# A change to a kernel

A Trainium2 kernel in raw Bass. Each change is traced through the code before it is run; then its result is given, and at the end why.

## The inputs

From the reference program:

~~~python
kernel_name = 'mk_perceiver_d1_seqx_r2_a6c956'
~~~

The reference program's inputs, by name, type and shape:

~~~text
x: float32 [8, 64, 512]
ctx_1024: float32 [8, 1601, 512]
L0_xattn_Wq: float32 [512, 512]
L0_xattn_bq: float32 [512]
L0_xattn_Wk: float32 [512, 512]
L0_xattn_bk: float32 [512]
L0_xattn_Wv: float32 [512, 512]
L0_xattn_bv: float32 [512]
L0_xattn_ln_gamma: float32 [512]
L0_xattn_ln_beta: float32 [512]
L0_attn_q_weight: float32 [512, 16, 32]
L0_attn_v_weight: float32 [512, 16, 32]
L0_attn_out_w: float32 [512, 512]
L0_attn_out_b: float32 [512]
L0_ffn_w_q: float32 [512, 512]
L0_ffn_w_k: float32 [512, 512]
L0_ffn_w_gate: float32 [512, 64]
L0_ffn_value_experts: float32 [8, 8, 512, 64]
L0_ffn_output_experts: float32 [8, 8, 64, 512]
~~~

## The kernel

This version passes the check below. Parts that the changes do not touch are left out, as marked.

~~~python
from contextlib import ExitStack
from math import sqrt
import concourse.bass as bass
from concourse import mybir
F32 = mybir.dt.float32
F32R = mybir.dt.float32r
BF16 = mybir.dt.bfloat16
ALU = mybir.AluOpType
ACT = mybir.ActivationFunctionType
AX_X = mybir.AxisListType.X
P = 128
MASKED = -1e30
LN_EPS = 1e-5
def perceiver_block(nc, a, out):
    B, S, D = a["x"].shape
    T = a["ctx_1024"].shape[1]
    N = B * S
    KC = D // P
    NT = N // P
# ... lines 20 to 23 left out
    H1 = 16
    D1 = D // H1
    H2 = 8
    D2 = D // H2
    NE = 8
    NG = S // 16
    INV1 = 1.0 / sqrt(D1)
# ... lines 31 to 34 left out
    with ExitStack() as ctx:
        def sb(name, shape, dt=F32):
            return ctx.enter_context(nc.sbuf_tensor(name, shape, dt))
        def sem(name):
            return ctx.enter_context(nc.semaphore(name))
        raw = sb("raw", [P, NSLOT, D])
        hi = sb("hi", [P, NSLOT, D], F32R)
        lo = sb("lo", [P, NSLOT, D], F32R)
        xres = sb("xres", [P, NT, D])
        xn = sb("xn", [P, NT, D])
        qT = sb("qT", [P, KC, N])
        g32 = sb("g32", [P, KC, D])
        mb = sb("mb", [P, KC, D])
        wk = sb("wk", [P, KC, D])
        kv = sb("kv", [P, B, D])
        sx = sb("sx", [P, B, D])
        wvh = sb("wvh", [P, KC, D], F32R)
        wvl = sb("wvl", [P, KC, D], F32R)
        gh = sb("gh", [P, KC, D], F32R)
        gl = sb("gl", [P, KC, D], F32R)
        par = sb("par", [P, 3, D])
        psum_tmp = sb("psum_tmp", [P, D])
        bq = sb("bq", [P, KC])
# ... lines 58 to 67 stand in the diff
        hm4 = sb("hm4", [64, 4])
        which = sb("which", [64, 16])
# ... lines 70 to 76 stand in the diff
        vareps = sb("vareps", [P, NT])
        rstd = sb("rstd", [P, NT])
        negmax = sb("negmax", [P, 2, 4])
# ... lines 80 to 85 left out
        wv_raw = sx[:, 4:8, :]
        z = sx[:, 0:4, :]
        tmp = raw[:, 9:11, :]
        wg_raw = raw[:, 8, :].rearrange("p (k n) -> p k n", n=P)
# ... lines 90 to 96 stand in the diff
        gate_rep = [wk, g32]
        o_buf = [mb, qT]
        gm_rows = nc.dram_tensor("gm_rows", [H2 * NE, N], F32).ap()
        ering = sxf[:, 2112:2112 + 2 * D].rearrange("p (r n) -> p r n", r=2)
        gateT = sxf[:, 3136:3136 + N]
        gsc = raw[:, 11, :].rearrange("p (r n) -> p r n", r=2)
        gates = gsc[:, 0, :]
        gsel = gsc[:, 1, :]
# ... lines 105 to 114 stand in the diff
        first_hi, first_lo = sem("first_hi"), sem("first_lo")
        ld_bk, ld_bv, ld_wv2, ld_wg = (sem(s) for s in ("ld_bk", "ld_bv", "ld_wv2", "ld_wg"))
        ld_w = [sem("ld_w0"), sem("ld_w1")]
        consts, bfconst = sem("consts"), sem("bfconst")
        c_mm, c_done, ld_bq = sem("c_mm"), sem("c_done"), sem("ld_bq")
        s_stats, s_aggr, s_var, s_rstd, s_norm = (
            [sem(f"{s}{n}") for n in range(4)] for s in ("s_stats", "s_aggr", "s_var", "s_rstd", "s_norm"))
        xT_mm, xT_hi, xT_lo = sem("xT_mm"), sem("xT_hi"), sem("xT_lo")
        w_hi, w_lo = sem("w_hi"), sem("w_lo")
        q_mm, q_done = sem("q_mm"), sem("q_done")
        ctx_hi, ctx_lo, ctx_sum, sum_out = (sem(s) for s in ("ctx_hi", "ctx_lo", "ctx_sum", "sum_out"))
        gram_mm, cr_act, cr_dve, g_up, mir_mm, g_add, gt_mm, gh_done, gl_done = (
            sem(s) for s in ("gram_mm", "cr_act", "cr_dve", "g_up", "mir_mm", "g_add", "gt_mm", "gh_done", "gl_done"))
        m_mm, m_done, kv_mm, kv_done = (sem(s) for s in ("m_mm", "m_done", "kv_mm", "kv_done"))
        half_ones, s_mm, srow_done, sT_mm, s_done, r_mm, pick_done = (
            sem(s) for s in ("half_ones", "s_mm", "srow_done", "sT_mm", "s_done", "r_mm", "pick_done"))
        bk_near, rk_near, rv_sum, right_near, rb_done, r2_mm, r2_done = (
# ... lines 132 to 140 stand in the diff
        k_done, wg_hi_done, wg_lo_done, gl_mm, gT_done, gl2_mm, ge_done, g_step, gm_done = (
            sem(s) for s in ("k_done", "wg_hi_done", "wg_lo_done", "gl_mm", "gT_done", "gl2_mm", "ge_done", "g_step", "gm_done"))
        gmT_mm, gmT_done, gm_stored = (sem(s) for s in ("gmT_mm", "gmT_done", "gm_stored"))
        ld_rep = [sem("ld_rep0"), sem("ld_rep1")]
        ones64_done = sem("ones64_done")
        v_zero, v_mm, v_gated, v_added = (sem(s) for s in ("v_zero", "v_mm", "v_gated", "v_added"))
        den_mm, rden_done, rr_done, num_mm, oT_done = (sem(s) for s in ("den_mm", "rden_done", "rr_done", "num_mm", "oT_done"))
        o_mul, o_hi, o_lo, out_mm, fin, st_out = (sem(s) for s in ("o_mul", "o_hi", "o_lo", "out_mm", "fin", "st_out"))
        block = ctx.enter_context(nc.Block())
        W_Q1, W_OUT, W_Q2, W_K2, W_VE, W_OE = 0, 1, 2, 3, 4, 4 + NE
# ... lines 151 to 153 left out
        def half(h):
            return slice(4 * h, 4 * h + 4)
        def parts(e):
            return NT * (e + 1) if e < 2 else 2 * NT + e - 1
        def of_tile(i):
            return slice(i * P, (i + 1) * P)
        def num_tile(i):
            return bank[i][:, :].rearrange("p (k n) -> p k n", n=P)
        def chunk(c):
            return (slice(ROWS * c, ROWS * c + ROWS), P) if c < CH else (slice(CH * ROWS, CH * ROWS + 1), REM)
# ... lines 164 to 168 left out
            return t[:, P:16 * P].rearrange("p (m n) -> p m n", m=3)[:, :, 2 * P:4 * P]
        def xT_bank(n, k):
            return (6 + k % 2, (1, 2, 4, 5)[k], k)[n]
# ... lines 172 to 178 stand in the diff
            return bank[(1, 2, 4, 5)[g]]
        def att_bank(i):
            return bank[(5, 0, 3, 7)[i]]
        def head_block(t, c, j):
            return t[D1 * j:D1 * j + D1, D1 * c:D1 * c + D1]
        def by_head_of(t):
            return t.rearrange("p (c j d) -> p c j d", j=4, d=D1)
        def spread_heads(t):
            return t[:, 0:P].rearrange("p (c d) -> p c d", d=D1).unsqueeze(2).broadcast_to([P, KC, 4, D1])
        near_heads = headmask[:, :].rearrange("p (j d) -> p j d", d=D1).unsqueeze(1).broadcast_to([P, KC, 4, D1])
        def right_of(b):
            return raw[0:64, 4 + b, :] if b < B - 1 else psum_tmp[0:64, :]
        def by_tile(t):
            return t.rearrange("p (c j d) -> p c j d", j=4, d=D1)
        def near4(rows):
# ... lines 194 to 208 stand in the diff
            return pe.matmul(dst, wl, xh, start=False, stop=last)
        @block.sync
        def _(sp):
# ... lines 212 to 225 left out
            sp.dma_start(mb[:, :, :], blocks(a["WqT"])).then_inc(ld_wq, 16)
            sp.dma_start(kv[:, 0:4, :], blocks(a["qw"])).then_inc(ld_qv, 16)
            sp.dma_start(kv[:, 4:8, :], blocks(a["vw"])).then_inc(ld_qv, 16)
# ... lines 229 to 244 left out
            sp.dma_start(left[0:32, :], a["bk"].rearrange("(o d) -> o d", o=1).broadcast_to([32, D])).then_inc(ld_bk, 16)
            sp.dma_start(right, a["bv"].rearrange("(o d) -> o d", o=1).broadcast_to([64, D])).then_inc(ld_bv, 16)
# ... lines 247 to 256 left out
            sp.dma_start(raw[:, half(0), :], blocks(a["wq2"])).then_inc(ld_w[0], 16)
            sp.wait_ge(w_lo, 4)
            sp.dma_start(raw[:, half(1), :], blocks(a["wk2"])).then_inc(ld_w[1], 16)
            def load_expert(name, e, before):
                sp.wait_ge(w_lo, before)
                sp.dma_start(raw[:, half(e % 2), :], blocks(a[name][e])).then_inc(ld_w[e % 2], 16)
            def load_gates(e):
                rows = gm_rows.rearrange("(k hh e) n -> hh e k n", hh=2, e=NE)
                for hh in range(2):
                    sp.dma_start(gate_rep[e % 2][hh * D2:(hh + 1) * D2, :, :],
                                 rows[hh, e].unsqueeze(0).broadcast_to([D2, KC, N])).then_inc(ld_rep[e % 2], 16)
# ... lines 268 to 289 left out
            sp.wait_ge(st_out, 16 * NT)
        @block.gpsimd
        def _(pool):
# ... lines 293 to 322 stand in the diff
                pool.wait_ge(s_var[n], i + 1)
                pool.tensor_tensor(rstd[:, i:i + 1], vareps[:, i:i + 1], expo[:, 0:1], ALU.pow).then_inc(s_rstd[n], 1)
            def sums(b, first):
                n = 0
                for t in range(1, NSLOT):
# ... lines 328 to 339 left out
                        for i in range(NT):
                            rstd_of(0, i)
                    pool.tensor_tensor(psum_tmp[0:k, :], (raw[:, 0, :] if t == 1 else psum_tmp[0:k, :]), raw[0:k, t, :],
# ... lines 343 to 363 stand in the diff
            masks()
            with pool.Fori(1, B) as b:
                sums(b, False)
            pool.wait_ge(s_norm[0], NT)
            pool.wait_ge(ld_par, 48)
            for i in range(NT):
                pool.tensor_tensor(xres[:, i, :], xres[:, i, :], beta[:, :], ALU.add).then_inc(xb_done, 1)
# ... lines 371 to 376 left out
            def add_out_b(i):
                pool.wait_ge(s_norm[2], i + 1)
                pool.tensor_tensor(xres[:, i, :], xres[:, i, :], out_b[:, :], ALU.add).then_inc(ob_done, 1)
# ... lines 380 to 382 left out
            rstd_of(2, 3)
            add_out_b(3)
            pool.wait_ge(kv_mm, B)
# ... lines 386 to 392 stand in the diff
                for i in range(NT):
                    pool.wait_ge(v_gated, e * NT + i + 1)
                    v = vals[:, i, :, :]
                    pool.tensor_tensor(v, v, tmp[:, i % 2, :].rearrange("p (h k) -> p h k", k=D2), ALU.add).then_inc(v_added, 1)
# ... lines 397 to 399 left out
        def _(act):
            def xT_high(n, ks=range(KC)):
                for k in ks:
                    act.wait_ge(xT_mm, KC * (n + n // 2) + k + 1)
                    act.activation(gh[:, k, :], bank[xT_bank(n, k)][:, :], ACT.Copy).then_inc(xT_hi, 1)
            def ctx_high(b, c, first):
# ... lines 406 to 409 left out
                act.activation(hi[0:k, r, :], raw[0:k, r, :], ACT.Copy).then_inc(ctx_hi, 1)
            def first_high(c, t):
# ... lines 412 to 416 left out
                act.activation(hi[:, r, :], raw[:, r, :], ACT.Copy).then_inc(first_hi if t < ROWS - 1 else ctx_hi, 1)
            def cross_rows(b):
# ... lines 419 to 421 left out
                for m in range(2):
                    act.activation(cross[:, m, :], bank[3 + m][:, :], ACT.Copy).then_inc(cr_act, 1)
                if isinstance(b, int) and b == B - 1:
                    act.wait_ge(s_mm, 1)
                    act.activation(srow, bank[7][:, :], ACT.Copy).then_inc(srow_done, 1)
# ... lines 427 to 485 left out
            def w_high(n, slot, count):
                act.wait_ge(ld_w[slot], 16 * count)
                act.activation(hi[:, half(slot), :], raw[:, half(slot), :], ACT.Copy).then_inc(w_hi, 1)
            m_copy(B - 2, (0,))
            act.wait_ge(sT_mm, 1)
            act.activation(scol[:, :, :].rearrange("p k (b r) -> p k b r", r=4),
                           bank[7][:, :].rearrange("p (k b r) -> p k b r", k=KC, b=B)[:, :, :, 0:4], ACT.Copy).then_inc(s_done, 1)
            m_copy(B - 2, (1,))
            w_high(W_Q1, 0, 1)
            m_copy(B - 2, (2,))
            def right_part(b):
                act.wait_ge(right_near, 1)
                act.activation(right_of(b), right, ACT.Copy, scale=batch_of[:, b:b + 1]).then_inc(rb_done, 1)
# ... lines 499 to 505 left out
            def xT_pair_high(n, h):
                for k in range(KC):
                    act.wait_ge(xT_mm, pair_base(n, h) + k + 1)
                    act.activation(gh[:, k, pair(h)], bank[xT_bank(n, k)][:, pair(h)], ACT.Copy).then_inc(xT_hi, 1)
# ... lines 510 to 559 stand in the diff
                if u >= 2:
                    act.wait_ge(eT_mm, u - 1)
                for s in range(4):
                    act.activation(ering[:, u % 2, s * P:(s + 1) * P], bank[u % 2][:, s * P:(s + 1) * P], ACT.Exp,
                                   bias=negmax[:, u % 2, s:s + 1], scale=1.0).then_inc(e_done, 1)
            act.wait_ge(ld_wg, 16)
            act.wait_ge(wg_hi_done, 1)
            act.activation(wg_hi, wg_raw, ACT.Copy).then_inc(wg_hi_done, 1)
            xT_pair_high(2, 0)
            act.wait_ge(op_mm, NT)
            w_high(W_K2, 1, 2)
            xT_pair_high(2, 1)
            for k in range(KC):
                act.wait_ge(q_mm, 2 * KC + k + 1)
                act.activation(qT[:, k, :], q2_bank(k)[:, :], ACT.Copy, scale=SCALE2).then_inc(q_done, 1)
            w_high(W_VE, 0, 3)
            act.wait_ge(gl_mm, 1)
            act.activation(gateT[0:H2 * NE, :], bank[0][0:H2 * NE, :], ACT.Copy).then_inc(gT_done, 1)
            act.wait_ge(gl2_mm, 1)
            act.activation(gates, bank[1][:, 0:NT * H2 * NE], ACT.Exp, scale=-1.0).then_inc(ge_done, 1)
            act.wait_ge(q_mm, 4 * KC)
            w_high(W_VE + 1, 1, 3)
            def expert_high(w, used):
                act.wait_ge(ld_w[w % 2], 16 * (3 + w // 2))
                act.wait_ge(used[0], used[1])
                act.activation(hi[:, half(w % 2), :], raw[:, half(w % 2), :], ACT.Copy).then_inc(w_hi, 1)
            for e in range(NE):
# ... lines 587 to 591 left out
                if e == 0:
                    act.wait_ge(gmT_mm, 1)
                    act.activation(gmT, bank[2][0:H2 * NE, :], ACT.Copy).then_inc(gmT_done, 1)
            def o_high(e, i):
                act.wait_ge(o_mul, NT * e + i + 1)
                act.activation((wvh, gh)[e][:, :, of_tile(i)], o_buf[e][:, :, of_tile(i)], ACT.Copy).then_inc(o_hi, 1)
# ... lines 598 to 604 left out
            for e in range(2, NE):
                expert_high(NE + e, (out_mm, e - 1))
                act.wait_ge(o_mul, parts(e))
                act.activation((wvh, gh)[e % 2][:, :, :], o_buf[e % 2][:, :, :], ACT.Copy).then_inc(o_hi, 1)
        @block.tensor
        def _(pe):
            def value_query_products():
                pe.wait_ge(ld_qv, 32)
                pe.wait_ge(g_up, 2)
                for c in range(KC):
                    for k in range(KC):
                        for j in range(4):
                            cols = slice(c * P + D1 * j, c * P + D1 * j + D1)
                            mm = pe.matmul(head_block(bank[0], c, j), kv[:, k, cols], kv[:, 4 + k, cols], start=(k == 0), stop=(k == KC - 1))
                mm.then_inc(c_mm, 1)
            def transposes_2(h):
                if h:
                    pe.wait_ge(xT_lo, pair_base(2, h))
                for i in (2 * h, 2 * h + 1):
                    pe.wait_ge(s_norm[3], i + 1)
                    for k in range(KC):
                        mm = pe.transpose(bank[xT_bank(2, k)][:, i * P:(i + 1) * P], xn[:, i, k * P:(k + 1) * P], ident[:, :])
                        if i % 2:
# ... lines 628 to 634 stand in the diff
                    for i in range(NT):
                        pe.wait_ge(s_norm[0], i + 1)
                        mm = pe.transpose(bank[xT_bank(0, k)][:, i * P:(i + 1) * P], xn[:, i, k * P:(k + 1) * P], ident[:, :])
                    mm.then_inc(xT_mm, 1)
            def first_queries(part):
                if part == 0:
                    pe.wait_ge(w_lo, 1)
                for c in (2 * part, 2 * part + 1):
                    if part:
                        pe.wait_ge(q_done, c - 1)
                    for k in range(KC):
                        if c == 0:
                            pe.wait_ge(xT_lo, max(KC - 1, k + 1))
                        cols = slice(c * P, (c + 1) * P)
                        mm = three(pe, bank[6 + c % 2][:, :], wvh[:, k, cols], wvl[:, k, cols], gh[:, k, :], gl[:, k, :],
# ... lines 650 to 709 left out
            def m_part(b, m, first):
# ... lines 711 to 720 left out
                for k in range(KC):
                    rows = slice(m * P, (m + 1) * P)
# ... lines 723 to 725 left out
            def kv_part(b):
# ... lines 727 to 730 left out
                for c in range(KC):
                    for k in range(KC):
                        for j in range(4):
                            cols = slice(c * P + D1 * j, c * P + D1 * j + D1)
                            mm = pe.matmul(head_block(bank[6], c, j), wk[:, k, cols], mb[:, k, cols],
                                           start=(k == 0 and not (last and c)), stop=(k == KC - 1 and not last), skip_group_check=last)
                if last:
                    for c in range(KC):
                        for j in range(4):
                            cols = slice(c * P + D1 * j, c * P + D1 * j + D1)
# ... lines 741 to 787 left out
            def rank2(b):
# ... lines 789 to 794 left out
                for c in range(KC):
                    cols = slice(c * P, (c + 1) * P)
                    mm = pe.matmul(bank[1 + b % 2][:, cols], left[:, cols], right_of(b)[:, cols], start=True, stop=True)
                mm.then_inc(r2_mm, 1)
            def attend(i):
# ... lines 800 to 810 left out
                for c in range(KC):
                    for b in (2 * i, 2 * i + 1):
                        cols = slice(c * P, (c + 1) * P)
# ... lines 814 to 844 left out
            def project_1(n):
                for c in range(KC):
                    if n == 0:
                        pe.wait_ge(y_done, (3, 2, 0, 4)[c])
                    for k in range(KC):
                        if c == 0:
                            pe.wait_ge(xT_lo, KC + KC * n + k + 1)
                        cols = slice(c * P, (c + 1) * P)
                        mm = three(pe, q1_bank(c)[:, pair(n)], hi[:, k, cols], lo[:, k, cols], gh[:, k, pair(n)], gl[:, k, pair(n)],
# ... lines 854 to 869 left out
            for g in range(NG):
                for c in range(KC):
# ... lines 872 to 949 stand in the diff
                    pe.wait_ge(gmT_done, 1)
                else:
                    pe.wait_ge(eT_done, u - 1)
                for s in range(4):
                    mm = pe.transpose(bank[2 + u % 2][:, s * P:(s + 1) * P], ering[:, u % 2, s * P:(s + 1) * P], ident[:, :])
                mm.then_inc(eT_mm, 1)
            def out_part(i, ks):
                for k in ks:
                    pe.wait_ge(pT_lo, k + 1)
                    rows = slice(i * P, (i + 1) * P)
                    mm = three(pe, out_bank(i)[:, :], wvh[:, k, rows], wvl[:, k, rows], hi[:, 4 + k, :], lo[:, 4 + k, :],
                               k == 0, k == KC - 1)
# ... lines 962 to 980 stand in the diff
                ne = H2 * NE
                for i in range(NT):
                    mm = pe.transpose(bank[1][:, i * ne:(i + 1) * ne], gateT[0:ne, i * P:(i + 1) * P], ident[0:ne, 0:ne])
                mm.then_inc(gl2_mm, 1)
            def queries(c, h):
                if h == 0:
                    pe.wait_ge(x2_done, c + 1)
                for k in range(KC):
                    if c == 0:
                        pe.wait_ge(xT_lo, pair_base(2, h) + k + 1)
                    cols = slice(c * P, (c + 1) * P)
                    mm = three(pe, q2_bank(c)[:, pair(h)], hi[:, k, cols], lo[:, k, cols], gh[:, k, pair(h)], gl[:, k, pair(h)],
# ... lines 993 to 995 left out
            def keys(c):
                for k in range(KC):
                    cols = slice(c * P, (c + 1) * P)
# ... lines 999 to 1001 left out
            pe.wait_ge(pT_lo, KC)
# ... lines 1003 to 1021 left out
            def logits_2(i):
                rows = slice(i * P, (i + 1) * P)
# ... lines 1024 to 1030 stand in the diff
                    pe.matmul(bank[hh][:, :], identb[:, :], causal[:, :], start=True, stop=False)
                for n in range(4):
                    for hh in range(2):
                        j = slice(D2 * hh, D2 * hh + D2)
                        mm = pe.matmul(bank[hh][:, n * P:(n + 1) * P], qT[j, n, rows], mb[j, n, rows], start=False, stop=(n == 3))
                mm.then_inc(lg_mm, 1)
            def turn_gm():
                pe.wait_ge(gm_done, 1)
                ne = H2 * NE
                for i in range(NT):
                    mm = pe.transpose(bank[2][0:ne, i * P:(i + 1) * P], gm[:, i * ne:(i + 1) * ne], ident[:, :])
                mm.then_inc(gmT_mm, 1)
            def value_block(e, i):
                if e:
                    pe.wait_ge(v_gated, e * NT + i - 3)
                for k in range(KC):
                    rows = slice(i * P, (i + 1) * P)
                    mm = three(pe, bank[4 + i][:, :], gh[:, k, rows], gl[:, k, rows], hi[:, 4 * (e % 2) + k, :],
# ... lines 1049 to 1085 left out
            def output_products(e):
                pe.wait_ge(w_lo, e + (7 + NE))
                bh, bl = ((wvh, wvl), (gh, gl))[e % 2]
                for i in range(NT):
# ... lines 1090 to 1097 left out
                    for k in range(KC):
                        rows = slice(i * P, (i + 1) * P)
# ... lines 1100 to 1108 left out
        def _(dve):
# ... lines 1110 to 1153 left out
            def gl_low(b):
                dve.wait_ge(gh_done, b * 3 + 1)
                dve.tensor_tensor(lower(glf), mir[:, 0:2, :].rearrange("p m n -> p (m n)")[:, 0:6 * P].rearrange("p (m n) -> p m n", m=3),
                                  lower(ghf).bitcast(F32), ALU.subtract).then_inc(gl_done, 1)
                dve.wait_ge(g_add, b * 5 + 5)
                dve.wait_ge(gh_done, b * 3 + 3)
                dve.tensor_tensor(upper(glf, 5 * P), upper(g32f, 5 * P), upper(ghf, 5 * P).bitcast(F32), ALU.subtract).then_inc(gl_done, 1)
                dve.tensor_tensor(last_block(glf), last_block(g32f), last_block(ghf).bitcast(F32), ALU.subtract).then_inc(gl_done, 1)
            def kv_copy(b):
                dve.wait_ge(kv_mm, b + 1)
                dve.tensor_tensor(by_head_of(kv[:, b, :]), spread_heads(bank[6]), near_heads, ALU.mult).then_inc(kv_done, 1)
            def sum_copy(b):
                dve.wait_ge(ctx_sum, b * NADD + NADD)
                dve.tensor_scalar(sx[:, b, :], psum_tmp[:, :], 1.0, None, ALU.mult).then_inc(sum_out, 1)
# ... lines 1168 to 1186 left out
            dve.tensor_tensor(wvl[:, :, :], mb[:, :, :], wvh[:, :, :].bitcast(F32), ALU.subtract).then_inc(w_lo, 1)
# ... lines 1188 to 1191 left out
            g_sums(0, True)
            dve.wait_ge(ld_bq, 16)
            query_copy(0)
# ... lines 1195 to 1201 stand in the diff
            query_copy(2)
            query_copy(3)
            ctx_low(1, 2)
            dve.wait_ge(w_hi, 2)
            dve.tensor_tensor(wvl[:, :, :], wv_raw, wvh[:, :, :].bitcast(F32), ALU.subtract).then_inc(w_lo, 1)
# ... lines 1207 to 1212 stand in the diff
            dve.wait_ge(pick_done, 2)
            dve.tensor_tensor(batch_of[:, :], which[:, 0:B], which[:, B:2 * B], ALU.add).then_inc(pick_done, 1)
            cross_copy(1, False)
# ... lines 1216 to 1231 left out
            def w_low(n, slot):
                dve.wait_ge(w_hi, n + 3)
                dve.tensor_tensor(lo[:, half(slot), :], raw[:, half(slot), :], hi[:, half(slot), :].bitcast(F32),
                                  ALU.subtract).then_inc(w_lo, 1)
# ... lines 1236 to 1240 left out
            dve.tensor_tensor(by_tile(left[top, :]), by_tile(left[top, :]), near4(top), ALU.mult).then_inc(bk_near, 1)
# ... lines 1242 to 1244 left out
            dve.scalar_tensor_tensor(out=right[top, :], in0=right[top, :], scalar=float(T), in1=bank[0][top, :],
                                     op0=ALU.mult, op1=ALU.add).then_inc(rv_sum, 1)
            dve.tensor_tensor(by_tile(left[low, :]), by_tile(bank[0][low, :]), near4(low), ALU.mult).then_inc(rk_near, 1)
            dve.wait_ge(rv_sum, 1)
            dve.wait_ge(pick_done, 3)
            dve.tensor_tensor(by_tile(right), by_tile(right), near4(slice(0, 64)), ALU.mult).then_inc(right_near, 1)
# ... lines 1251 to 1256 left out
            def part1_out(i):
# ... lines 1258 to 1265 left out
                dve.scalar_tensor_tensor(out=z[:, i, :], in0=xn[:, i, :], scalar=mv[:, i, 0:1], in1=gamma[:, :],
                                         op0=ALU.subtract, op1=ALU.mult).then_inc(z_done, 1)
            def part1_residual(i):
# ... lines 1269 to 1271 left out
                dve.scalar_tensor_tensor(out=xres[:, i, :], in0=z[:, i, :], scalar=rstd[:, i:i + 1], in1=xres[:, i, :],
                                         op0=ALU.mult, op1=ALU.add).then_inc(x1_done, 1)
                dve.wait_ge(x1_done, i + 1)
                norm_front(2, i)
            def xT_pair_low(n, h, ks):
                for k in ks:
                    dve.wait_ge(xT_hi, pair_base(n, h) + k + 1)
                    dve.tensor_tensor(gl[:, k, pair(h)], bank[xT_bank(n, k)][:, pair(h)], gh[:, k, pair(h)].bitcast(F32),
                                      ALU.subtract).then_inc(xT_lo, 1)
# ... lines 1281 to 1294 left out
            xT_pair_low(1, 0, range(KC))
            kv_copy(B - 1)
            part1_out(3)
# ... lines 1298 to 1347 stand in the diff
            def unit_max(u):
                dve.wait_ge(lg_mm, u // 2 + 1)
                if u >= 2:
                    dve.wait_ge(e_done, 4 * (u - 1))
                blocks4 = bank[u % 2][:, :].rearrange("p (s n) -> p s n", n=P)
                dve.tensor_reduce(rz[:, u % 2, :], blocks4, AX_X, ALU.max).then_inc(mx_done, 1)
                dve.wait_ge(mx_done, u + 1)
                dve.tensor_scalar(negmax[:, u % 2, :], rz[:, u % 2, :], -1.0, None, ALU.mult).then_inc(nm_done, 1)
            def unit_eT(u, dst):
                dve.wait_ge(eT_mm, u + 1)
                dve.tensor_copy(dst, bank[2 + u % 2][:, :]).then_inc(eT_done, 1)
            w_low(W_Q2, 0)
            dve.wait_ge(wg_hi_done, 2)
            dve.tensor_tensor(wg_lo, wg_raw, wg_hi.bitcast(F32), ALU.subtract).then_inc(wg_lo_done, 1)
            def part2_out(i):
                dve.wait_ge(op_mm, i + 1)
                dve.wait_ge(ob_done, i + 1)
                dve.tensor_tensor(xres[:, i, :], xres[:, i, :], out_bank(i)[:, :], ALU.add).then_inc(x2_done, 1)
# ... lines 1366 to 1485 left out
def kernel(x, ctx_1024, L0_xattn_Wq, L0_xattn_bq, L0_xattn_Wk, L0_xattn_bk, L0_xattn_Wv, L0_xattn_bv,
# ... lines 1487 to 1491 left out
    D = x.shape[-1]
# ... lines 1493 to 1514 left out
~~~

## The check

Each version is built for the chip and then run in the instruction-level simulator with its race detector on. The run must end, and the outputs must be finite and agree with the reference within bounds. A version can fail by a data race, a semaphore race, a deadlock, NaN or inf, wrong values, a read of memory that it has not written, or a refusal by the build. The simulator fills memory that was never written with NaN and refuses most reads of bytes that still belong to an earlier tile.

## Change 1, to the kernel above

~~~diff
--- before.py
+++ after.py
@@ -58,10 +58,10 @@
         ident = sb("ident", [P, P])
         identb = sb("identb", [P, P], BF16)
         headmask = sb("headmask", [P, P])
-        samepos = sb("samepos", [P, P])
-        sqb = sb("sqb", [P, NG, H1])
+        samepos = sb("samepos", [P, 8])
+        rowrec = sb("rowrec", [P, KC, 4 * NG])
         causal = sb("causal", [P, 4 * P], BF16)
-        neghalf = sb("neghalf", [P, P], F32R)
+        neghalf = sb("neghalf", [P, S])
         cb = sb("cb", [P, KC, P])
         scol = sb("scol", [P, KC, 4 * B])
         halves = sb("halves", [P, 48])
@@ -70,7 +70,6 @@
         batch_of = sb("batch_of", [64, B])
         ones = sb("ones", [P, 1])
         ones64 = sb("ones64", [P, D2])
-        pick = sb("pick", [P, 35])
         expo = sb("expo", [P, NT])
         stats = sb("stats", [P, NT, 6])
         mv = sb("mv", [P, NT, 2])
@@ -90,7 +89,7 @@
         wg_hi = hi[:, 8, :].rearrange("p (k n) -> p k n", n=P)
         wg_lo = lo[:, 8, :].rearrange("p (k n) -> p k n", n=P)
         sxf = sx[:, :, :].rearrange("p b d -> p (b d)")
-        vv = sxf[:, 0:NG * D].rearrange("p (g n) -> p g n", g=NG)
+        vv = sxf[:, 0:NG * H1 * (D1 + 1)].rearrange("p (g h d) -> p g h d", g=NG, h=H1)
         vals = sxf[:, 0:NT * D].rearrange("p (i h e) -> p i h e", i=NT, h=H2)
         gmT = sxf[0:H2 * NE, 3136:3136 + N]
         rden, oT = qT, xn
@@ -105,10 +104,9 @@
         gm = sxf[:, 3648:3648 + NT * H2 * NE]
         tie = sb("tie", [P, NT * H2 * NE])
         gmax = sb("gmax", [P, NT * H2])
-        acc = ctx.enter_context(nc.psum_tensor("acc", [P, 3, 512], F32))
-        mir = ctx.enter_context(nc.psum_tensor("mir", [P, 3, 512], F32))
-        bank = [acc[:, n, :] for n in range(3)] + [mir[:, n, :] for n in range(3)] + [
-            ctx.enter_context(nc.psum_tensor(f"bank{n}", [P, 512], F32)) for n in (6, 7)]
+        ps = ctx.enter_context(nc.psum_tensor("ps", [P, 8, 512], F32))
+        acc, mir = ps[:, 0:3, :], ps[:, 3:6, :]
+        bank = [ps[:, n, :] for n in range(8)]
         ld_x, ld_qv, ld_wq, ld_wv, ld_wk, ld_par = (sem(s) for s in ("ld_x", "ld_qv", "ld_wq", "ld_wv", "ld_wk", "ld_par"))
         ld_ctx = [sem(f"ld_ctx{c}") for c in range(CH + 1)]
         ld_first = sem("ld_first")
@@ -132,9 +130,9 @@
             sem(s) for s in ("bk_near", "rk_near", "rv_sum", "right_near", "rb_done", "r2_mm", "r2_done"))
         att_mm, y_done, xb_done, z_done, x1_done, ob_done = (
             sem(s) for s in ("att_mm", "y_done", "xb_done", "z_done", "x1_done", "ob_done"))
-        qq_done, qq_hi, qq_lo, vv_mm, vv_done, ones_done = (sem(s) for s in ("qq_done", "qq_hi", "qq_lo", "vv_mm", "vv_done", "ones_done"))
-        d_mm, d_exp, d_kept, sqb_mm, sqb_done, nv_mm, sv_mm, num_out, sv_rz, rep_mm, sv_done = (
-            sem(s) for s in ("d_mm", "d_exp", "d_kept", "sqb_mm", "sqb_done", "nv_mm", "sv_mm", "num_out", "sv_rz", "rep_mm", "sv_done"))
+        qq_done, vv_mm, vv_done, samepos_done = (sem(s) for s in ("qq_done", "vv_mm", "vv_done", "samepos_done"))
+        d_mm, d_exp, d_kept, d_rec, nv_mm, nv_done, vv_ones = (
+            sem(s) for s in ("d_mm", "d_exp", "d_kept", "d_rec", "nv_mm", "nv_done", "vv_ones"))
         lg_mm, mx_done, nm_done, e_done, eT_mm, eT_done = (
             sem(s) for s in ("lg_mm", "mx_done", "nm_done", "e_done", "eT_mm", "eT_done"))
         pT_mm, pT_hi, pT_lo, op_mm, x2_done = (sem(s) for s in ("pT_mm", "pT_hi", "pT_lo", "op_mm", "x2_done"))
@@ -172,7 +170,7 @@
         def pair_base(n, h):
             return KC * (2 * n - 1) + KC * h
         def q2_bank(c):
-            return bank[(7, 6, 4, 5)[c]]
+            return bank[(6, 7, 4, 5)[c]]
         def q1_bank(c):
             return bank[(3, 0, 6, 7)[c]]
         def vv_bank(g):
@@ -194,15 +192,20 @@
             return hm4[rows, :].unsqueeze(1).unsqueeze(3).broadcast_to([rows.stop - rows.start, KC, 4, D1])
         def pair(n):
             return slice(2 * P * n, 2 * P * n + 2 * P)
-        num = bank[6]
-        def rep(c):
-            return bank[(7, 7, 4, 5)[c]]
-        def near_of(h):
-            return kv[:, h % 12, :] if h % 12 < 8 else sx[:, h % 12 - 4, :]
+        def near_heads_of(c):
+            return kv[:, 2 * c:2 * c + 2, :].rearrange("p k n -> p (k n)")
+        def num_bank(c, g):
+            return (0, 2, 4, 0)[c] + g // 2
+        def num_heads(c):
+            return ps[:, num_bank(c, 0):num_bank(c, 0) + 2, 0:8 * (D1 + 1)].rearrange("p k (h d) -> p k h d", d=D1 + 1)
+        def turn_bank(c):
+            return bank[(6, 7, 2, 3)[c]]
+        def natural(t):
+            return t.rearrange("p (t s q) -> p s t q", t=B, q=8)
+        def grouped(t):
+            return t.rearrange("p (s t q) -> p s t q", t=B, q=8)
         def out_bank(i):
-            return bank[(7, 6, 4, 5)[i]]
-        def trio(r):
-            return range(3 * r, min(3 * r + 3, H1))
+            return bank[(6, 7, 4, 5)[i]]
         def three(pe, dst, wh, wl, xh, xl, first, last):
             pe.matmul(dst, wh, xh, start=first, stop=False)
             pe.matmul(dst, wh, xl, start=False, stop=False)
@@ -293,30 +296,25 @@
             pool.memset(ident[:, :], 0.0).then_inc(consts, 1)
             pool.memset(identb[:, :], 0.0).then_inc(consts, 1)
             pool.memset(headmask[:, :], 1.0).then_inc(consts, 1)
-            pool.memset(samepos[:, :], 0.0).then_inc(consts, 1)
             pool.memset(causal[:, :], 0.0).then_inc(consts, 1)
             pool.memset(ones[:, :], 1.0).then_inc(consts, 1)
             pool.memset(halves[:, :], 0.0).then_inc(half_ones, 1)
             pool.wait_ge(half_ones, 1)
             pool.memset(halves[:, 16:32], 1.0).then_inc(half_ones, 1)
             pool.memset(ones64[:, :], 1.0).then_inc(ones64_done, 1)
-            pool.memset(pick[:, :], 0.0).then_inc(ones_done, 1)
-            pool.wait_ge(ones_done, 1)
-            pool.memset(pick[:, 3:4], 1.0).then_inc(ones_done, 1)
-            pool.memset(pick[:, 7:35], 1.0).then_inc(ones_done, 1)
             pool.memset(expo[:, :], -0.5).then_inc(consts, 1)
-            pool.memset(neghalf[:, :].bitcast(F32), -0.5).then_inc(consts, 1)
+            pool.memset(neghalf[:, :], -0.5).then_inc(consts, 1)
             tie4 = tie[:, :].rearrange("p (g e) -> p g e", e=NE)
             for e in range(NE):
                 pool.memset(tie4[:, :, e], float(NE - e)).then_inc(consts, 1)
-            pool.wait_ge(consts, 8 + NE)
+            pool.wait_ge(consts, 7 + NE)
             for m in (ident, identb):
                 pool.affine_select(out=m[:, :], in_=m[:, :], compare_op=ALU.not_equal, fill=1.0, base=0,
                                    pattern=[[-1, P]], channel_multiplier=1).then_inc(consts, 1)
             hm = headmask[:, :].rearrange("p (h d) -> p h d", d=D1)
             pool.affine_select(out=hm, in_=hm, compare_op=ALU.is_ge, fill=0.0, base=0,
                                pattern=[[-D1, 4], [0, D1]], channel_multiplier=1).then_inc(consts, 1)
-            pool.wait_ge(consts, 11 + NE)
+            pool.wait_ge(consts, 10 + NE)
             pool.affine_select(out=hm, in_=hm, compare_op=ALU.is_ge, fill=0.0, base=D1 - 1,
                                pattern=[[D1, 4], [0, D1]], channel_multiplier=-1).then_inc(consts, 1)
             def rstd_of(n, i):
@@ -343,21 +341,12 @@
                                        ALU.add).then_inc(ctx_sum, 1)
                     n += 1
             def masks():
-                pm = samepos[:, :].rearrange("p (s q) -> p s q", q=16)
-                for t in range(P // 16):
-                    for k in ((-1, 1) if t else (1,)):
-                        n = 2 * t - (1 if k < 0 else 0)
-                        if n:
-                            pool.wait_ge(bfconst, n)
-                        pool.affine_select(out=pm, in_=pm, compare_op=ALU.not_equal, fill=1.0, base=-16 * t * k,
-                                           pattern=[[0, P // 16], [-1, 16]], channel_multiplier=1).then_inc(bfconst, 1)
-                n0 = 2 * (P // 16) - 1
                 cz = causal[:, :].rearrange("p (r b j) -> p r b j", r=4, b=2)
                 pool.affine_select(out=cz[:, :, 1, :], in_=cz[:, :, 1, :], compare_op=ALU.is_ge, fill=MASKED, base=-S,
                                    pattern=[[0, 4], [-1, S]], channel_multiplier=1).then_inc(bfconst, 1)
                 pool.affine_select(out=cz[:, :, 0, :], in_=cz[:, :, 0, :], compare_op=ALU.is_ge, fill=MASKED, base=0,
                                    pattern=[[0, 4], [-1, S]], channel_multiplier=1).then_inc(bfconst, 1)
-                pool.wait_ge(bfconst, n0 + 2)
+                pool.wait_ge(bfconst, 2)
                 pool.affine_select(out=cz[:, :, 0, :], in_=cz[:, :, 0, :], compare_op=ALU.is_ge, fill=MASKED, base=S - 1,
                                    pattern=[[0, 4], [0, S]], channel_multiplier=-1).then_inc(bfconst, 1)
             sums(0, True)
@@ -386,7 +375,7 @@
             pool.memset(wg_raw[:, :, H2 * NE:P], 0.0).then_inc(wg_hi_done, 1)
             for i in range(NT):
                 rstd_of(3, i)
-            pool.wait_ge(sv_mm, KC)
+            pool.wait_ge(nv_mm, KC)
             pool.memset(vals[:, :, :, :], 0.0).then_inc(v_zero, 1)
             pool.wait_ge(v_zero, 1)
             def add_values(e):
@@ -510,50 +499,23 @@
             xT_pair_high(1, 0)
             xT_pair_high(1, 1)
             w_high(W_OUT, 1, 1)
-            def regroup(t):
-                return t.rearrange("p (g t q) -> p t g q", t=P // 16, q=16)
             for k in range(KC):
                 act.wait_ge(q_mm, KC + k + 1)
-                act.activation(regroup(qT[:, k, :]), q1_bank(k)[:, :].rearrange("p (t g q) -> p t g q", g=NG, q=16),
-                               ACT.Copy).then_inc(q_done, 1)
-                act.activation(regroup(xn[:, k, :]), q1_bank(k)[:, :].rearrange("p (t g q) -> p t g q", g=NG, q=16),
-                               ACT.Square).then_inc(qq_done, 1)
-                act.wait_ge(qq_done, k + 1)
-                act.activation(wvh[:, k, :], xn[:, k, :], ACT.Copy).then_inc(qq_hi, 1)
-            act.wait_ge(sqb_mm, 1)
-            act.activation(sqb[:, :, :], bank[3][:, 0:NG * H1].rearrange("p (g h) -> p g h", h=H1), ACT.Copy,
-                           scale=-INV1).then_inc(sqb_done, 1)
-            act.wait_ge(sqb_done, 1)
-            def nearness(h):
-                act.wait_ge(d_mm, h // 3 + 1)
-                if h >= 12:
-                    act.wait_ge(sv_mm, h // 4 - 2)
-                for g in range(NG):
-                    cols = slice(g * P, (g + 1) * P)
-                    act.activation(near_of(h)[:, cols], bank[h % 6][:, cols], ACT.Exp,
-                                   bias=sqb[:, g, h:h + 1], scale=2.0 * INV1).then_inc(d_exp, 1)
+                act.activation(grouped(qT[:, k, :]), natural(q1_bank(k)[:, :]), ACT.Copy).then_inc(q_done, 1)
+                act.activation(grouped(xn[:, k, :]), natural(q1_bank(k)[:, :]), ACT.Square).then_inc(qq_done, 1)
+            def nearness(c):
+                act.wait_ge(d_mm, c // 2 + 1)
+                act.activation(near_heads_of(c).rearrange("p (j n) -> p j n", j=4),
+                               ps[:, half(c // 2), pair(c % 2)], ACT.Exp, scale=2.0 * INV1).then_inc(d_exp, 1)
             def near_high(c):
-                act.wait_ge(sv_done, c + 1)
-                act.activation(wvh[:, c, :], mb[:, c, :], ACT.Copy).then_inc(pT_hi, 1)
-            def near_out(c):
-                act.wait_ge(nv_mm, c + 1)
-                if c >= 2:
-                    act.wait_ge(sv_done, c - 1)
-                act.activation(xn[:, c % 2, :], num[:, :], ACT.Copy).then_inc(num_out, 1)
-            for h in range(H1):
-                nearness(h)
-                if h == 6:
-                    near_out(0)
-                if h == 9:
-                    near_out(1)
-                if h == 11:
-                    near_high(0)
-                if h == 13:
-                    near_out(2)
+                act.wait_ge(pT_mm, c + 1)
+                act.activation(natural(wvh[:, c, :]), grouped(turn_bank(c)[:, :]), ACT.Copy).then_inc(pT_hi, 1)
+            for c in range(KC):
+                nearness(c)
+            near_high(0)
             near_high(1)
-            near_out(3)
+            w_high(W_Q2, 0, 2)
             near_high(2)
-            w_high(W_Q2, 0, 2)
             near_high(3)
             def exps(u):
                 act.wait_ge(nm_done, u + 1)
@@ -628,7 +590,7 @@
                             mm.then_inc(xT_mm, 1)
             def first_transposes(part):
                 if part == 0:
-                    pe.wait_ge(consts, 12 + NE)
+                    pe.wait_ge(consts, 11 + NE)
                 else:
                     pe.wait_ge(xT_lo, 2)
                 for k in (2 * part, 2 * part + 1):
@@ -872,78 +834,59 @@
                     pe.wait_ge(q_done, KC + c + 1)
                     mm = pe.matmul(vv_bank(g)[:, c * P:(c + 1) * P], qT[:, c, g * P:(g + 1) * P], cb[:, c, :], start=True, stop=True)
                 mm.then_inc(vv_mm, 1)
-            for c in range(KC):
-                pe.wait_ge(qq_done, c + 1)
+            def distances(p):
+                if p == 0:
+                    pe.wait_ge(vv_done, NG)
+                    pe.wait_ge(qq_done, KC)
+                for cg in range(2):
+                    for j in range(4):
+                        row = slice(D1 * j, D1 * j + D1)
+                        other = xn[row, 2 * p:2 * p + 2, :].rearrange("p c (g s n) -> p (c g) s n", s=2, n=S)[:, :, cg, :]
+                        pe.matmul(ps[S * cg:S * cg + S, 4 * p + j, :], neghalf[row, :], other, start=True, stop=False,
+                                  skip_group_check=True)
+                for c in range(2):
+                    for g in range(NG):
+                        for part in range(2):
+                            for cg in range(2):
+                                tok = slice(g * P + S * cg, g * P + S * cg + S)
+                                for j in range(4):
+                                    row = slice(D1 * j, D1 * j + D1)
+                                    dst = ps[S * cg:S * cg + S, 4 * p + j, c * 2 * P + g * S:c * 2 * P + g * S + S]
+                                    if part == 0:
+                                        pe.matmul(dst, xn[row, 2 * p + c, tok], neghalf[row, :], start=False, stop=False, skip_group_check=True)
+                                    else:
+                                        mm = pe.matmul(dst, qT[row, 2 * p + c, tok], qT[row, 2 * p + c, tok], start=False, stop=True,
+                                                       skip_group_check=True)
+                mm.then_inc(d_mm, 1)
+            def near_values(c):
+                pe.wait_ge(d_kept, c + 1)
+                if c == 0:
+                    pe.wait_ge(d_exp, 2)
+                    pe.wait_ge(vv_ones, 1)
+                if c == 3:
+                    pe.wait_ge(nv_done, 1)
                 for g in range(NG):
-                    mm = pe.matmul(bank[3][:, g * H1 + 4 * c:g * H1 + 4 * c + 4], xn[:, c, g * P:(g + 1) * P],
-                                   headmask[:, :].rearrange("p (h d) -> p h d", d=D1)[:, :, 0], start=True, stop=True)
-            mm.then_inc(sqb_mm, 1)
-            def distances(r):
-                if r == 0:
-                    pe.wait_ge(vv_done, NG)
-                pe.wait_ge(qq_lo, min(3 * r + 2, H1 - 1) // 4 + 1)
-                if r == 1:
-                    pe.wait_ge(sqb_done, 1)
-                if r >= 2:
-                    pe.wait_ge(d_exp, 4 * (3 * r - 3))
-                place = [(bank[h % 6], slice(D1 * (h % 4), D1 * (h % 4) + D1), h // 4) for h in trio(r)]
-                for b, row, c in place:
-                    pe.matmul(b[:, :], neghalf[row, :], wvh[row, c, :], start=True, stop=False)
-                for b, row, c in place:
-                    pe.matmul(b[:, :], neghalf[row, :], wvl[row, c, :], start=False, stop=False)
+                    for j in range(4):
+                        for cg in range(2):
+                            row = slice(S * cg, S * cg + S)
+                            col = (g % 2) * 4 + j
+                            mm = pe.matmul(bank[num_bank(c, g)][row, col * (D1 + 1):(col + 1) * (D1 + 1)],
+                                           near_heads_of(c)[row, j * 2 * P + g * S:j * 2 * P + g * S + S],
+                                           vv[row, g, 4 * c + j, :], start=True, stop=True, skip_group_check=True)
+                mm.then_inc(nv_mm, 1)
+            def turn_values(c):
+                pe.wait_ge(nv_done, c + 1)
                 for g in range(NG):
                     tok = slice(g * P, (g + 1) * P)
-                    for b, row, c in place:
-                        mm = pe.matmul(b[:, tok], qT[row, c, tok], qT[row, c, tok], start=False, stop=(g == NG - 1))
-                mm.then_inc(d_mm, 1)
-            def near_values(c):
-                if c:
-                    pe.wait_ge(num_out, c)
-                pe.wait_ge(d_kept, 4 * c + 4)
-                for g in range(NG):
-                    tok = slice(g * P, (g + 1) * P)
-                    for j in range(4):
-                        h = 4 * c + j
-                        mm = pe.matmul(num[D1 * j:D1 * j + D1, tok], vv[:, g, h * D1:(h + 1) * D1], near_of(h)[:, tok], start=True, stop=True)
-                mm.then_inc(nv_mm, 1)
-            def near_sums(c):
-                if c == 0:
-                    pe.wait_ge(ones_done, 3)
-                if c == 1:
-                    pe.wait_ge(sv_done, 1)
-                if c >= 2:
-                    pe.wait_ge(d_exp, 4 * 12)
-                for g in range(NG):
-                    tok = slice(g * P, (g + 1) * P)
-                    for j in range(4):
-                        mm = pe.matmul(rep(c)[D1 * j:D1 * j + D1, 0:P], pick[:, 3 - g:3 - g + D1], near_of(4 * c + j)[:, tok],
-                                       start=(g == 0), stop=(g == NG - 1))
-                mm.then_inc(sv_mm, 1)
-            def spread(c):
-                pe.wait_ge(sv_rz, c + 1)
-                for g in range(NG):
-                    for j in range(4):
-                        rows = slice(D1 * j, D1 * j + D1)
-                        mm = pe.matmul(rep(c)[rows, g * P:(g + 1) * P], ident[rows, D1 * j + g:D1 * j + g + 1].broadcast_to([D1, D1]),
-                                       xn[rows, 2 + c % 2, 0:P], start=True, stop=True)
-                mm.then_inc(rep_mm, 1)
+                    mm = pe.transpose(turn_bank(c)[:, tok], mb[:, c, tok], ident[:, :])
+                mm.then_inc(pT_mm, 1)
             distances(0)
             distances(1)
-            distances(2)
             near_values(0)
-            near_sums(0)
-            distances(3)
             near_values(1)
-            spread(0)
-            distances(4)
-            distances(5)
-            near_sums(1)
-            near_values(2)
-            near_sums(2)
-            spread(1)
-            spread(2)
-            near_values(3)
-            near_sums(3)
+            pe.wait_ge(d_exp, KC)
+            turn_values(0)
+            turn_values(1)
             def transpose_e(u):
                 pe.wait_ge(e_done, 4 * (u + 1))
                 if u < 2:
@@ -962,19 +905,15 @@
                 if k == KC - 1:
                     mm.then_inc(op_mm, 1)
             pe.wait_ge(w_lo, 4)
-            pe.wait_ge(sv_done, 2)
-            out_part(0, (0,))
-            spread(3)
-            out_part(0, (1,))
-            pe.wait_ge(num_out, KC)
+            near_values(2)
+            out_part(0, (0, 1))
+            near_values(3)
             out_part(1, (0, 1))
-            pe.wait_ge(sv_done, 3)
+            turn_values(2)
+            turn_values(3)
             out_part(2, (0, 1))
             for i in range(3):
-                out_part(i, (2,))
-            for i in range(3):
-                out_part(i, (KC - 1,))
-            pe.wait_ge(sv_done, KC)
+                out_part(i, (2, 3))
             out_part(3, range(KC))
             def turn_gates():
                 pe.wait_ge(gT_done, 1)
@@ -1024,7 +963,7 @@
                 if i == 0:
                     pe.wait_ge(k_done, KC)
                     pe.wait_ge(q_done, 2 * KC + 4)
-                    pe.wait_ge(bfconst, 2 * (P // 16) + 2)
+                    pe.wait_ge(bfconst, 3)
                 else:
                     pe.wait_ge(e_done, 8 * i)
                 for hh in range(2):
@@ -1195,7 +1134,7 @@
             ctx_low(1, 0)
             query_copy(1)
             dve.wait_ge(c_mm, 1)
-            dve.wait_ge(consts, 12 + NE)
+            dve.wait_ge(consts, 11 + NE)
             dve.tensor_tensor(by_head_of(cb[:, :, :].rearrange("p k n -> p (k n)")), spread_heads(bank[0]), near_heads,
                               ALU.mult).then_inc(c_done, 1)
             ctx_low(1, 1)
@@ -1207,6 +1146,7 @@
             dve.wait_ge(gh_done, 3)
             dve.tensor_tensor(gl[:, :, :], g32[:, :, :], gh[:, :, :].bitcast(F32), ALU.subtract).then_inc(gl_done, 3)
             ctx_low(1, 3)
+            dve.tensor_reduce(samepos[:, :], ident[:, :].rearrange("p (m q) -> p q m", q=8), AX_X, ALU.add).then_inc(samepos_done, 1)
             sub = ident[0:64, 0:64]
             dve.tensor_reduce(hm4[:, :], sub.rearrange("p (n j) -> p j n", j=4), AX_X, ALU.add).then_inc(pick_done, 1)
             dve.tensor_reduce(which[:, :], sub.rearrange("p (n j) -> p n j", j=4), AX_X, ALU.add).then_inc(pick_done, 1)
@@ -1298,50 +1238,38 @@
             part1_residual(3)
             norm_back(2, 3)
             xT_pair_low(1, 1, range(KC))
-            for k in range(KC):
-                dve.wait_ge(qq_hi, k + 1)
-                dve.tensor_tensor(wvl[:, k, :], xn[:, k, :], wvh[:, k, :].bitcast(F32), ALU.subtract).then_inc(qq_lo, 1)
+            dve.memset(vv[:, :, :, D1:D1 + 1], 1.0).then_inc(vv_ones, 1)
             for g in range(NG):
                 dve.wait_ge(vv_mm, g + 1)
-                dve.tensor_scalar(vv[:, g, :], vv_bank(g)[:, :], INV1, None, ALU.mult).then_inc(vv_done, 1)
+                dve.tensor_scalar(vv[:, g, :, 0:D1], vv_bank(g)[:, :].rearrange("p (h d) -> p h d", d=D1), INV1, None,
+                                  ALU.mult).then_inc(vv_done, 1)
             w_low(W_OUT, 1)
-            def keep_near(h):
-                dve.wait_ge(d_exp, 4 * (h + 1))
-                dve.wait_ge(bfconst, 2 * (P // 16) - 1)
-                e = near_of(h).rearrange("p (g n) -> p g n", n=P)
-                dve.scalar_tensor_tensor(out=e, in0=e, scalar=1.0, in1=samepos[:, :].unsqueeze(1).broadcast_to([P, NG, P]),
+            def keep_near(c):
+                dve.wait_ge(d_exp, c + 1)
+                dve.wait_ge(samepos_done, 1)
+                e = near_heads_of(c).rearrange("p (n q) -> p n q", q=8)
+                dve.scalar_tensor_tensor(out=e, in0=e, scalar=1.0, in1=samepos[:, :].unsqueeze(1).broadcast_to([P, P, 8]),
                                          op0=ALU.min, op1=ALU.mult).then_inc(d_kept, 1)
-            def near_recip(c):
-                dve.wait_ge(sv_mm, c + 1)
-                dve.reciprocal(xn[:, 2 + c % 2, 0:P], rep(c)[:, 0:P]).then_inc(sv_rz, 1)
             def near_norm(c):
-                dve.wait_ge(num_out, c + 1)
-                dve.wait_ge(rep_mm, c + 1)
-                dve.tensor_tensor(mb[:, c, :].rearrange("p (t g q) -> p g t q", g=NG, q=16),
-                                  xn[:, c % 2, :].rearrange("p (g t q) -> p g t q", g=NG, q=16),
-                                  rep(c)[:, :].rearrange("p (g t q) -> p g t q", g=NG, q=16), ALU.mult).then_inc(sv_done, 1)
+                dve.wait_ge(nv_mm, c + 1)
+                dve.reciprocal(rowrec[:, c, :].rearrange("p (k h) -> p k h", k=2), num_heads(c)[:, :, :, D1]).then_inc(d_rec, 1)
+                dve.wait_ge(d_rec, c + 1)
+                per_head = rowrec[:, c, :].rearrange("p (k h) -> p k h", k=2).unsqueeze(3).broadcast_to([P, 2, 8, D1])
+                dve.tensor_tensor(mb[:, c, :].rearrange("p (k h d) -> p k h d", k=2, d=D1), num_heads(c)[:, :, :, 0:D1], per_head,
+                                  ALU.mult).then_inc(nv_done, 1)
             def near_low(c):
                 dve.wait_ge(pT_hi, c + 1)
-                dve.tensor_tensor(wvl[:, c, :], mb[:, c, :], wvh[:, c, :].bitcast(F32), ALU.subtract).then_inc(pT_lo, 1)
-            for h in range(8):
-                keep_near(h)
-            near_recip(0)
-            keep_near(8)
+                dve.tensor_tensor(natural(wvl[:, c, :]), grouped(turn_bank(c)[:, :]), natural(wvh[:, c, :].bitcast(F32)),
+                                  ALU.subtract).then_inc(pT_lo, 1)
+            keep_near(0)
+            keep_near(1)
+            keep_near(2)
             near_norm(0)
-            keep_near(9)
-            keep_near(10)
-            keep_near(11)
-            near_recip(1)
-            keep_near(12)
-            keep_near(13)
+            near_norm(1)
+            keep_near(3)
             near_low(0)
-            near_recip(2)
-            near_norm(1)
-            keep_near(14)
-            keep_near(15)
+            near_low(1)
             near_norm(2)
-            near_recip(3)
-            near_low(1)
             near_norm(3)
             near_low(2)
             near_low(3)
~~~

### Trace

1. Hunks in order, with KC=4, NT=4, NG=4, B=8, S=64, D1=32, N=D=512.
   - `samepos` shrinks to [P,8], `rowrec` [P,4,16] is new, `neghalf` becomes F32 [P,64]; `sqb` and `pick` go.
   - `vv` becomes [P,4,16,33] in `sxf`.
   - PSUM becomes one tensor `ps` of eight banks, with `acc`, `mir` and `bank` as views.
   - Semaphores: `samepos_done`, `d_rec`, `nv_done`, `vv_ones` are new; the qq_hi, sqb, sv, rep and `ones_done` families go.
   - `q2_bank` and `out_bank` become (6,7,4,5). New helpers: `num_bank`, `turn_bank`, `natural`, `grouped`.
   - Pool: counts of `consts` and `bfconst` change; the wait before the `vals` memset becomes `nv_mm` >= 4.
   - ACT: regrouping, `nearness(c)`, `near_high(c)`. PE: `distances(p)`, `near_values`, `turn_values`, `out_part` order. DVE: `samepos` reduce, ones memset, `keep_near`, `near_norm`, `near_low`.

2. Constant counts. The memsets on `consts` are ident, identb, headmask, causal, ones, expo, neghalf: 7, plus NE. Two identities and one headmask select give 10+NE, and the last select gives 11+NE. Both printed consumers now wait for 11+NE. `bfconst` gets two selects, a wait for 2, then a third; `logits_2` waits for 3. The counts close.

3. Who writes `samepos`? The reduce of `ident` over m gives 1 where p%8 equals q. It follows DVE's own `consts` 11+NE wait, and `keep_near` waits `samepos_done`. Input [P,8,16] reduces to [P,8], as declared.

4. Layout. `natural` reads token t*64+s*8+q and `grouped` places it at s*64+t*8+q; both views are [P,8,8,8]. Each 64-token block s holds eight positions of eight batches. With s=2g+cg, block s occupies partitions 64cg..64cg+63 of `vv` group g. Row%8 and column%8 are both the position, so the small mask is right for every block.

5. Space of `vv`: 4*16*33 = 2112 columns, and `ering` starts at 2112. Does the ones memset hit live data? Columns 0..2047 are `z`, whose last reader `part1_residual(3)` is followed by `dve.wait_ge(x1_done, i + 1)`. Columns 2048..2111 are `sx[:, 4, 0:64]`. The printed users are `sum_copy` and `wv_raw`, both far earlier; DVE has since waited on later PE increments. Any other alias would be in left-out lines.

6. `distances(0)` writes banks 0-3 and `distances(1)` banks 4-7. Old contents: q1 banks 3,0,6,7 are read by ACT up to `qq_done` 4; `vv_bank` 1,2,4,5 are read by DVE up to `vv_done` 4. Both are waited at p=0.
   First matmul: j=0, cg=0 writes [0:64, bank 4p, 512] from [32,64] and a moving view [32,8,64], 512 columns; `(c g)` merges since 4*128=512. Start covers the whole bank on two quadrants, so later `start=False` products add. Middle trip c=1,g=2,cg=1,j=3: columns 256+128..447, partitions 64-127, rows 96-127. Last trip: c=1,g=3, columns 448..511. The sum is q·k - |q|²/2 - |k|²/2, scaled by 2*INV1, which replaces the former bias. Both operands are F32.

7. Do different row tiles collide? In `distances`, row tile j only goes to bank 4p+j. In `near_values`, rows 64cg write partitions 64cg of one shared bank, cg=0 beside cg=1. The Trainium skill's PSUM page quotes the vendor against different row tiles in one bank, but its measured error is for one bank × quadrant. These outputs have disjoint quadrants, and the removed `spread` used the same diagonal arrangement of 32-row tiles. A residual risk, with no shared quadrant.

8. `nearness(c)` reads banks 0-3 (c=0,1) or 4-7 (c=2,3), columns 256*(c%2); output is kv rows 2c,2c+1 as [P,4,256]. `d_mm` 1 or 2 covers the writes. All 128 partitions and 512 columns are written. Multi-bank reads by one instruction are allowed in the Trainium skill's advanced details page. The old kv readers on PE precede `d_mm`.

9. `near_values`. c=0 writes banks 0,1 and c=1 writes 2,3, after `d_exp` 2: ACT has finished with banks 0-3. c=2 writes 4,5 after `pe.wait_ge(d_exp, KC)`. c=3 reuses 0,1 after `nv_done` 1. Column slot (g%2)*4+j times 33 ends at 264. Each product has start=True with disjoint columns; clearing bits leaves data, and nothing accumulates later. Column 32 sums against ones, guarded by `vv_ones`.

10. `near_norm(c)`: reciprocal [P,2,8], wait `d_rec`, then [P,2,8,32] multiply into `mb` at g*128+j*32+d. There is one PSUM input and three free dims. Partition cg*64+row transposes to column g*128+cg*64+row, the grouped order. `near_high` and `near_low` then return natural order. The diagonal term near 1 keeps the divisor nonzero.

11. Turn banks: 6,7 after `d_exp` 4; bank 2 at `nv_done` 3 and bank 3 at `nv_done` 4, past `near_norm(1)`'s reads. DVE subtracts only after `pT_hi`, so the two readers never share bank 6, 7, 2 or 3 at once. `out_part(0)` enters bank 6 after `pT_lo` 1; its k=1 wait reaches 2 before `out_part(1)` enters bank 7. Banks 4,5 are free from `nv_done` 3. The new `q2_bank` order equals `out_bank`, so `x2_done` c+1 frees the right bank. `transposes_2` uses banks 0-3; its position is partly left out, but `pe.wait_ge(pT_lo, KC)` is printed before it.

12. Deadlock? DVE does keep 0,1,2, norm 0,1, keep 3, low 0,1, norm 2,3, low 2,3. PE does values 0,1, `d_exp` 4, turn 0,1, `w_lo` 4 (already given by `w_low(W_OUT, 1)`), values 2, out_part 0 needing `pT_lo` 2, values 3, out_part 1, turn 2,3. ACT gives nearness 0-3, high 0,1, then W_Q2, then high 2,3. DVE's low 1 precedes norm 2, and PE's values 2 needs only `d_kept` 3. No cycle; each count is reached.

13. WAR on reused buffers: `vals` is cleared after `nv_mm` 4, the last `vv` read. `hi[:, half(0)]` is overwritten after ACT saw `q_mm` 8. `mb` is written after `nv_mm`, past the PE reads in `kv_part`. SBUF use shrinks slightly.

14. No fault survives. The riskiest new access is `near_values(3)` rewriting banks 0,1, closed by `pe.wait_ge(nv_done, 1)`; next are the paired row tiles in one bank and the 3-D moving view against a 2-D output. The forecast is a pass.

Verdict before the run: it passes the check (chance of passing: 84 in 100).

### Result

The version passed the check. It also gave the right result on a Trainium2 chip.

## Why change 1 passed

A near version failed with a data race:

~~~text
PsumBankConflict: PSUM bank conflict (core 0): PE WRITE(ps) and the earlier Activation READ(ps) both use PSUM bank 0, partitions 0-31, and nothing orders them: the earlier instruction is Activation instruction #164 and engine PE is only synchronized with Activation instructions through #163.
Prior Instruction I-694 : ACT Activation wait:S[d_mm]>=1 out=[dt.float32@kv_set+1024:[[4096, 128], [1, 1024]]] in=[dt.float32@ps_set+256:[[4096, 128], [512, 4], [1, 256]], 0, 0.35355339059327373, 0] func=ActivationFunctionType.Exp  update:S[d_exp]++1
[cut]
~~~

From that version to this one:

~~~diff
--- before.py
+++ after.py
@@ -861,5 +861,7 @@
             def near_values(c):
                 pe.wait_ge(d_kept, c + 1)
-                pe.wait_ge(vv_ones, 1)
+                if c == 0:
+                    pe.wait_ge(d_exp, 2)
+                    pe.wait_ge(vv_ones, 1)
                 if c == 3:
                     pe.wait_ge(nv_done, 1)
~~~

`nearness(c)` reads one column half of each of four banks, while `near_values(c)` writes columns 0 to 263 of two banks. `nearness(0)` and `nearness(1)` both read banks 0-3, because each uses `ps[:, half(c // 2), pair(c % 2)]`. `near_values(0)` writes banks 0 and 1. Its first wait, `pe.wait_ge(d_kept, c + 1)`, asks for one kept result. DVE gives that after `d_exp` 1, so it covers `nearness(0)` only. The line that protects bank 0 is `pe.wait_ge(d_exp, 2)` under `if c == 0:`.

The near version lacks that line. Its message names Activation instruction #164, with output at `kv_set+1024` and input at `ps_set+256`, which is `nearness(1)`. PE was synchronized only through #163, `nearness(0)`. The PE write is likely the first one of `near_values(0)`, since the message gives bank 0 and partitions 0-31. Moving `vv_ones` under `c == 0` takes nothing away, as PE passes its waits in order.

For c=1 the same wait and `d_kept` 2 suffice, for c=2 `pe.wait_ge(d_exp, KC)` stands before the writes to banks 4 and 5, and for c=3 `nv_done` 1 covers DVE's reads. The deciding rule is in the message and the Trainium skill's PSUM page: two engines on one bank and quadrant must be ordered, whatever columns they touch.

The trace in hindsight. The forecast was right. Step 9 decided it: "c=0 writes banks 0,1 and c=1 writes 2,3, after `d_exp` 2: ACT has finished with banks 0-3". That is the line the near version lacked. Step 14 ranked a different access, `near_values(3)`, as the riskiest; its closing line `nv_done` 1 holds as well.

Step 7 left a doubt about two row tiles writing different quadrants of one bank; the result shows the simulator accepts it and the chip run came out right. Steps 5 and 11 rested partly on left-out lines, for other aliases in `sxf` and for the place of `transposes_2`; the pass shows no fault there.

To carry over. When a change lets one producer's banks be read in column halves by several instructions, check that the next writer of a bank waits for the last of those reads, not only for the one whose data it consumes.
